# A change to a kernel

A Trainium2 kernel in raw Bass. Each change is traced through the code before it is run; then its result is given, and at the end why.

## The inputs

From the reference program:

~~~python
kernel_name = 'mk_perceiver_d2_seqx_r2_3d34b5'
~~~

The reference program's inputs, by name, type and shape:

~~~text
x: float32 [8, 64, 512]
ctx_1024: float32 [8, 1601, 512]
L0_xattn_q_w: float32 [512, 512]
L0_xattn_q_b: float32 [512]
L0_xattn_k_w: float32 [512, 512]
L0_xattn_k_b: float32 [512]
L0_xattn_v_w: float32 [512, 512]
L0_xattn_v_b: float32 [512]
L0_xattn_o_w: float32 [512, 512]
L0_xattn_o_b: float32 [512]
L0_attn_Wq: float32 [512, 1024]
L0_attn_Wk: float32 [512, 1024]
L0_attn_Wv: float32 [512, 1024]
L0_attn_Wo: float32 [1024, 512]
L0_attn_bo: float32 [512]
L0_ffn_w_gate: float32 [1408, 512]
L0_ffn_w_up: float32 [1408, 512]
L0_ffn_w_down: float32 [512, 1408]
L1_xattn_Wq: float32 [512, 512]
L1_xattn_bq: float32 [512]
L1_xattn_Wk: float32 [512, 512]
L1_xattn_bk: float32 [512]
L1_xattn_Wv: float32 [512, 512]
L1_xattn_bv: float32 [512]
L1_xattn_Wo: float32 [512, 512]
L1_xattn_bo: float32 [512]
L1_xattn_rel_k_table: float32 [65, 32]
L1_xattn_rel_v_table: float32 [65, 32]
L1_attn_ln1_g: float32 [512]
L1_attn_ln1_b: float32 [512]
L1_attn_ln2_g: float32 [512]
L1_attn_ln2_b: float32 [512]
L1_attn_time_decay: float32 [512]
L1_attn_time_first: float32 [512]
L1_attn_time_mix_k: float32 [512]
L1_attn_time_mix_v: float32 [512]
L1_attn_time_mix_r: float32 [512]
L1_attn_att_Wk: float32 [512, 512]
L1_attn_att_Wv: float32 [512, 512]
L1_attn_att_Wr: float32 [512, 512]
L1_attn_att_Wo: float32 [512, 512]
L1_attn_cm_k: float32 [512]
L1_attn_cm_r: float32 [512]
L1_attn_ffn_Wk: float32 [2048, 512]
L1_attn_ffn_Wr: float32 [512, 512]
L1_attn_ffn_Wv: float32 [512, 2048]
L1_ffn_Win: float32 [512, 64]
L1_ffn_bin_: float32 [64]
L1_ffn_W1: float32 [64, 16]
L1_ffn_b1: float32 [64, 16]
L1_ffn_W2: float32 [64, 16]
L1_ffn_b2: float32 [64]
L1_ffn_Wout: float32 [64, 512]
L1_ffn_bout: float32 [512]
~~~

## The kernel

This version passes the check below. Parts that the changes do not touch are left out, as marked.

~~~python
from contextlib import ExitStack
import numpy as np
import concourse.bass as bass
from concourse import mybir
from concourse.alu_op_type import AluOpType as ALU
ACT = mybir.ActivationFunctionType
AX = mybir.AxisListType
F32 = mybir.dt.float32
F32R = mybir.dt.float32r
U32 = mybir.dt.uint32
P = 128
B, SQ, D = 8, 64, 512
SK = 1601
TOK = B * SQ
NT = TOK // P
KC = D // P
NH = 16
# ... lines 18 to 39 left out
    def tensor(self, name, shape, dt=F32):
        t = self.nc.alloc_sbuf_tensor_at(name, shape, dt, offset=self.at)
        self.placed[name] = (self.at, shape)
        self.at += -(-4 * int(np.prod(shape[1:])) // 32) * 32
        return t
# ... lines 45 to 78 left out
    def tensor(self, pe, t, bank, src, ident):
        pe.wait_ge(self.tile_ready, t + 1)
        for c in range(KC):
            last = self.nc.tensor.transpose(bank[:, c * P:(c + 1) * P], src[:, t, c * P:(c + 1) * P], ident)
        last.then_inc(self.transposed, 1)
# ... lines 84 to 86 left out
def linear_to_tokens(nc, bank, xt, t, w, n0, n1, chunks=KC):
    for c in range(chunks):
        last = nc.tensor.matmul(bank[:, 0:n1 - n0], xt[:, c, t * P:(t + 1) * P], w[:, c, n0:n1],
                                start=(c == 0), stop=(c == chunks - 1))
    return last
def linear_to_features(nc, bank, w, g, xt, chunks=KC):
    for c in range(chunks):
        last = nc.tensor.matmul(bank, w[:, c, g * P:(g + 1) * P], xt[:, c, :], start=(c == 0), stop=(c == chunks - 1))
    return last
class Queries:
    def __init__(self, nc, s, turned, ready):
        self.nc, self.s, self.turned, self.ready = nc, s, turned, ready
    def scalar(self, act, t):
        act.wait_ge(self.turned, t + 1)
        for h in range(4):
            rows = slice(32 * h, 32 * h + 32)
            for b in range(2):
                self.nc.scalar.copy(self.s.BQ[rows, h // 2:HP:2, 2 * t + b, (h % 2) * SQ:(h % 2 + 1) * SQ],
                                    self.s.bank(4 + t)[rows, :].rearrange("p (g b q) -> p g b q", g=KC, b=2)[:, :, b, :]).then_inc(self.ready, 1)
    def tensor(self, pe, t):
        pe.wait_ge(self.ready, 8 * (t + 1))
def local_projections(nc, sem, s):
    with ExitStack() as ctx:
# ... lines 110 to 124 left out
        S = {n: sem("b1_" + n) for n in "x_hi x_lo k_hi k_lo v_hi v_lo q_hi q_lo xt_hi xt_lo".split()}
# ... lines 126 to 131 left out
        bank = s.bank
# ... lines 133 to 141 left out
        queries = Queries(nc, s, qt_ps, sem("bq0_in"))
        block = ctx.enter_context(nc.Block())
        @block.sync
        def _(sp):
            sp.dma_start(kvx[:], s.dram["ctx64"]).then_inc(l_ctx, 16)
            sp.dma_start(w0k[:], s.dram["w0k"]).then_inc(l_wk, 16)
            sp.dma_start(s.X[:], s.dram["x"]).then_inc(l_x, 16)
# ... lines 149 to 152 left out
            sp.dma_start(s.mask[:], s.dram["mask"]).then_inc(l_const, 16)
# ... lines 154 to 158 left out
        def _(pe):
# ... lines 160 to 173 left out
            def project(dst, x_hi, x_lo, n, t):
                return split_product(nc, dst, ((lambda c: x_hi[:, c, tile(t)], lambda c: x_lo[:, c, tile(t)]),
                                               (lambda c: hi[n][:, c, :], lambda c: lo[n][:, c, :])))
            pe.wait_ge(S["v_lo"], KC)
            for t in range(NT):
                project(bank(4 + t), hi["x"], lo["x"], "v", t).then_inc(kv_ps, 1)
# ... lines 180 to 184 left out
            for t in range(NT):
                pe.wait_ge(S["xt_lo"], t + 1)
                pe.wait_ge(kv_out, NT + t + 1)
                project(bank(4 + t), xt_hi, s.xt_lo, "q", t).then_inc(q_ps, 1)
# ... lines 189 to 191 left out
                for g in range(KC):
                    last = nc.tensor.transpose(bank(t)[:, g * P:(g + 1) * P], rk[:, t, g * P:(g + 1) * P], s.ident[:])
                last.then_inc(kt_ps, 1)
            for t in range(NT):
                pe.wait_ge(q_roped, t + 1)
                for g in range(KC):
                    last = nc.tensor.transpose(bank(4 + t)[:, g * P:(g + 1) * P], rq[:, t, g * P:(g + 1) * P], s.ident[:])
                last.then_inc(qt_ps, 1)
        @block.scalar
        def _(act):
            for n, loaded in (("x", l_ctx), ("k", l_wk), ("v", l_wv), ("q", l_wq)):
                act.wait_ge(loaded, 16)
                for c in range(KC):
                    nc.scalar.copy(hi[n][:, c], whole[n][:, c]).then_inc(S[n + "_hi"], 1)
            for t in range(NT):
                act.wait_ge(nm.transposed, t + 1)
                nc.scalar.copy(xt_hi[:, :, t * P:(t + 1) * P], bank(t).rearrange("p (c n) -> p c n", c=KC)).then_inc(S["xt_hi"], 1)
            for t in range(NT):
                act.wait_ge(kt_ps, t + 1)
                nc.scalar.copy(s.KT[:, 0:KC, t * P:(t + 1) * P],
                               bank(t).rearrange("p (g n) -> p g n", g=KC)).then_inc(kq_in, 1)
            act.wait_ge(bq_zero, 1)
            queries.scalar(act, 0)
        @block.gpsimd
        def _(pool):
            ch = Chain(pool, pl)
            ch.link(nc.gpsimd.memset(s.half[:], -0.5))
            nc.gpsimd.memset(s.BQ[:], 0.0).then_inc(bq_zero, 1)
            for t in range(NT):
                nm.pool(pool, t)
            pool.wait_ge(l_const, 16 * 7)
            for t in range(NT):
                pool.wait_ge(kv_out, t + 1)
                rotate(nc.gpsimd, ch, yk, rk, tk, t).then_inc(k_roped, 1)
                pool.wait_ge(k_roped, t + 1)
        @block.vector
        def _(dve):
            ch = Chain(dve, dv)
            def rest(n):
                for c in range(KC):
                    dve.wait_ge(S[n + "_hi"], c + 1)
                    nc.vector.tensor_tensor(lo[n][:, c], whole[n][:, c], hi[n][:, c].bitcast(F32), ALU.subtract).then_inc(S[n + "_lo"], 1)
            rest("x"), rest("k")
            dve.wait_ge(l_x, 16)
            nm.vector(dve, ch, s.X, s.XN)
            rest("v")
            dve.wait_ge(l_kb, 16)
            for t in range(NT):
                dve.wait_ge(kv_ps, t + 1)
                nc.vector.tensor_tensor(yk[:, t, :], bank(t), s.bias["kb"][:], ALU.add).then_inc(kv_out, 1)
            rest("q")
            dve.wait_ge(l_const, 16 * 7)
            for t in range(NT):
                dve.wait_ge(kv_ps, NT + t + 1)
                nc.vector.tensor_tensor(s.V[:, t, 0:D], bank(4 + t), s.bias["vb"][:], ALU.add).then_inc(kv_out, 1)
            for t in range(NT):
                dve.wait_ge(S["xt_hi"], t + 1)
                nc.vector.tensor_tensor(s.xt_lo[:, :, t * P:(t + 1) * P], bank(t).rearrange("p (c n) -> p c n", c=KC),
                                        xt_hi[:, :, t * P:(t + 1) * P].bitcast(F32), ALU.subtract).then_inc(S["xt_lo"], 1)
            for t in range(NT):
                dve.wait_ge(q_ps, t + 1)
                nc.vector.tensor_tensor(yq[:, t, :], bank(4 + t), s.bias["qb"][:], ALU.add).then_inc(q_out, 1)
                dve.wait_ge(q_out, t + 1)
                rotate(nc.vector, ch, yq, rq, tq, t).then_inc(q_roped, 1)
                dve.wait_ge(q_roped, t + 1)
    return queries
def small_attention(nc, sem, s, name, dh, scale, mask, w_out, out_bias, prefetch, at, nm, pt_at=None, beside=None, queries=None):
    with ExitStack() as ctx:
        m = Region(nc, at)
        sb = lambda n, shape: m.tensor(name + n, shape)
        per = P // dh
        groups = NH // per
        pairs_in_group = per // 2
        sc = s.XN[:].rearrange("p a n -> p (a n)").rearrange("p (t b h k) -> p t b h k", t=2, b=2, h=HP)
        pr = s.XT[:].rearrange("p a n -> p (a n)").rearrange("p (t h b k) -> p t h b k", t=2, h=HP, b=2)
        pT = (Region(nc, pt_at) if pt_at else m).tensor(name + "pT", [P, 2, HP, P])
        oT = sb("oT", [P, groups, TOK])
        mx, sm = sb("mx", [P, 2, 2, HP]), sb("sm", [P, 2, 2, HP])
        assert m.at <= nc.sbuf_usable_end
        s_ps, s_free, shifted, exped, p_ready = (sem(name + n) for n in ("s_ps", "s_free", "shifted", "exped", "p_ready"))
# ... lines 272 to 277 stand in the diff
            for n, dst, src in prefetch:
                sp.dma_start(dst, src).then_inc(s.loaded[n], 16)
        @block.tensor
        def _(pe):
# ... lines 282 to 292 stand in the diff
            def values(t):
# ... lines 294 to 301 stand in the diff
                pe.wait_ge(pt_out, t + 1)
                if t >= 1:
                    pe.wait_ge(o_out, t)
                for b in range(2):
                    for h in range(NH):
                        g, r = h // per, h % per * dh
                        last = nc.tensor.matmul(bank(4 + b)[r:r + dh, g * SQ:(g + 1) * SQ],
                                                s.V[b * SQ:(b + 1) * SQ, t, h * dh:(h + 1) * dh],
                                                pT[b * SQ:(b + 1) * SQ, t % 2, h // 2, h % 2 * SQ:(h % 2 + 1) * SQ],
                                                start=True, stop=True)
# ... lines 312 to 344 stand in the diff
                    dve.wait_ge(s_free, t + 1)
                    both = sc[:, t % 2]
                ch.link(nc.vector.tensor_reduce(mx[:, t % 2], both, AX.X, ALU.max))
                last = nc.vector.tensor_tensor(sc[:, t % 2], both, mx[:, t % 2].unsqueeze(3).broadcast_to([P, 2, HP, SQ]),
                                               ALU.subtract)
                last.then_inc(shifted, 1)
            def weigh(t):
                dve.wait_ge(exped, t + 1)
                ch.link(nc.vector.tensor_reduce(sm[:, t % 2], sc[:, t % 2], AX.X, ALU.add))
                ch.link(nc.vector.reciprocal(sm[:, t % 2], sm[:, t % 2]))
                if t >= 2:
                    dve.wait_ge(pt_ps, t - 1)
                nc.vector.tensor_tensor(pr[:, t % 2].rearrange("p h b k -> p b h k"), sc[:, t % 2],
                                        sm[:, t % 2].unsqueeze(3).broadcast_to([P, 2, HP, SQ]),
                                        ALU.mult).then_inc(p_ready, 1)
# ... lines 360 to 375 stand in the diff
            residual(NT - 1)
            nm.apply(dve, NT - 1, s.X, s.XN)
        @block.scalar
        def _(act):
            def exponentials(t):
                act.wait_ge(shifted, t + 1)
                nc.scalar.activation(sc[:, t % 2], sc[:, t % 2], ACT.Exp, scale=scale).then_inc(exped, 1)
            if queries:
                for t in range(1, NT):
                    queries.scalar(act, t)
            exponentials(0)
            for t in range(NT):
                if t + 1 < NT:
                    exponentials(t + 1)
                act.wait_ge(pt_ps, t + 1)
# ... lines 391 to 397 stand in the diff
                if beside:
                    beside.scalar(act, 2)
        @block.gpsimd
        def _(pool):
            for t in range(NT):
                nc.gpsimd.tensor_tensor(s.X[:, t, :], s.X[:, t, :], s.bias[out_bias][:], ALU.add).then_inc(xb_ready, 1)
            for t in range(NT):
                nm.pool(pool, t)
def split_product(nc, bank, parts, chunks=KC):
    (w_hi, w_lo), (x_hi, x_lo) = parts
    k = 0
    for w, x in ((w_hi, x_hi), (w_lo, x_hi), (w_hi, x_lo)):
        for c in range(chunks):
            last = nc.tensor.matmul(bank, w(c), x(c), start=(k == 0), stop=(k == 3 * chunks - 1))
            k += 1
    return last
GATE_GROUPS = ((0, 4), (4, 8), (8, IC))
GATE_ROWS = 4
WU_AHEAD = 5
class GateRounding:
    GRIDS = 4
    def __init__(self, nc, sem, s):
        self.nc, self.s, self.wg = nc, s, s.w["wg"]
        self.grids = Region(nc, s.xn_at).tensor("gate_grid", [P, self.GRIDS, D])
        self.loaded = [sem(f"gate_loaded{g}") for g in range(len(GATE_GROUPS))]
        self.divided, self.sized, self.added, self.rounded = (
            sem("gate_" + n) for n in ("divided", "sized", "added", "rounded"))
    def scale_of(self, r):
        return self.s.gate_scale[:, r].unsqueeze(2).broadcast_to([P, D // BLOCK, BLOCK])
    def load(self, sp):
        for g, (a, b) in enumerate(GATE_GROUPS):
            sp.dma_start(self.wg[:, a:b], self.s.dram["wg"][:, a:b]).then_inc(self.loaded[g], 16)
    def scales_of(self, dve, ch, g):
        v, (a, b) = self.nc.vector, GATE_GROUPS[g]
        dve.wait_ge(self.loaded[g], 16)
        for r in range(a, b):
            ch.add(v.tensor_reduce(self.s.gate_scale[:, r], blocks(self.wg[:, r]), AX.X, ALU.max, apply_absolute_value=True))
        ch.sync()
        sc, inv = self.s.gate_scale[:, a:b], self.s.gate_inverse[:, 0:b - a]
        ch.link(v.tensor_scalar(sc, sc, float(np.float32(1 / 6)), 1e-12, ALU.mult, ALU.max))
        ch.link(v.reciprocal(inv, sc))
        ch.link(v.tensor_scalar(inv, inv, -(1.0 - 2.0 ** -23), None, ALU.mult))
    def divide(self, dve, *rows):
        for r in rows:
            a = next(a for a, b in GATE_GROUPS if a <= r < b)
            inv = self.s.gate_inverse[:, r - a].unsqueeze(2).broadcast_to([P, D // BLOCK, BLOCK])
            self.nc.vector.tensor_tensor(blocks(self.wg[:, r]), blocks(self.wg[:, r]), inv, ALU.mult).then_inc(self.divided, 1)
    def size(self, act, r):
        act.wait_ge(self.divided, r + 1)
        if r >= self.GRIDS:
            act.wait_ge(self.rounded, r - self.GRIDS + 1)
        self.nc.scalar.activation(self.grids[:, r % self.GRIDS], self.wg[:, r], ACT.Abs, scale=WeightRounding.GRID).then_inc(self.sized, 1)
    def add(self, dve, *rows):
        for r in rows:
            q, grid = self.wg[:, r], self.grids[:, r % self.GRIDS]
            dve.wait_ge(self.sized, r + 1)
            self.nc.vector.scalar_tensor_tensor(q, grid, WeightRounding.GRID, q, ALU.max, ALU.add).then_inc(self.added, 1)
    def subtract(self, dve, *rows):
        for r in rows:
            q, grid = self.wg[:, r], self.grids[:, r % self.GRIDS]
            dve.wait_ge(self.added, r + 1)
            self.nc.vector.scalar_tensor_tensor(q, grid, WeightRounding.GRID, q, ALU.max, ALU.subtract).then_inc(self.rounded, 1)
    def join(self, dve, *rows):
        for r in rows:
            dve.wait_ge(self.rounded, r + 1)
            self.nc.vector.tensor_tensor(blocks(self.wg[:, r]), blocks(self.wg[:, r]), self.scale_of(r), ALU.mult)
def self_projections(nc, sem, s, nm):
    with ExitStack() as ctx:
        bq_zero = sem("bq1_zero")
        names = "k_ps k_out q_ps q_out v_ps v_out xt_hi xt_lo k_hi k_lo q_hi q_lo v_hi v_lo dve_step"
        S = {n: sem("b3_" + n) for n in names.split()}
        bank = s.bank
        m = Region(nc, s.tail)
        wk_hi, wq_hi = m.tensor("w1k_hi", [P, KC, 2 * D], F32R), m.tensor("w1q_hi", [P, KC, 2 * D], F32R)
        wv_hi = wk_hi
        xt_hi = Region(nc, s.bias_at).tensor("xt1_hi", [P, KC, TOK], F32R)
        xt_lo = s.xt_lo
        whole = {n: s.w["w1" + n] for n in "kqv"}
        hi = {"k": wk_hi, "q": wq_hi, "v": wv_hi}
        lo = {n: s.kept.rounded("w1" + n) for n in "kqv"}
# ... lines 478 to 492 left out
        def _(pool):
            nc.gpsimd.memset(s.BQ[:], 0.0).then_inc(bq_zero, 1)
# ... lines 495 to 515 left out
        def _(act):
# ... lines 517 to 534 left out
            for g in range(HP):
                rounded("v", g)
                act.wait_ge(S["q_ps"], g + 1)
                for h in range(2):
                    rows = slice(64 * h, 64 * h + 64)
                    nc.scalar.copy(s.BQ[rows, g, :, h * SQ:(h + 1) * SQ],
# ... lines 541 to 588 left out
class Fp4:
# ... lines 590 to 599 left out
    def divide(self, dve, ch, n, x):
# ... lines 601 to 603 left out
        ch.link(v.tensor_reduce(sc, x, AX.X, ALU.max, apply_absolute_value=True))
# ... lines 605 to 626 left out
class WeightRounding:
# ... lines 628 to 644 left out
    def vector(self, dve, ch, count):
        v = self.nc.vector
        for n in range(self.started, min(self.started + count, self.CHUNKS), 2):
# ... lines 648 to 652 left out
            for k in range(2):
                ch.add(v.tensor_reduce(self.scale_of(n + k), self.chunk(n + k), AX.X, ALU.max, apply_absolute_value=True))
# ... lines 655 to 689 left out
def fp4_layer(nc, sem, s, nm, after):
# ... lines 691 to 709 left out
    g_ps, u_ps, silu_done, h_done, y_ps, x_done = (sem("b5_" + n) for n in ("g_ps", "u_ps", "silu", "h_done", "y_ps", "x_done"))
    bank = s.bank
# ... lines 712 to 724 left out
    groups = [([w[:, r, c * P:(c + 1) * P] for c in range(KC)], wT[:, :, r * P:(r + 1) * P])
              for w, wT in ((wg, wgT), (wu, wuT)) for r in range(IC)]
    WEIGHTS = len(groups)
    ends = []
    for name, j, _ in chunks:
        if name == "x":
            groups.append(([s.XN[:, j, c * P:(c + 1) * P] for c in range(KC)], s.XT[:, :, j * P:(j + 1) * P]))
        else:
            w, wT = (wd, wdT) if name == "d" else (h, hT)
            groups += [([w[:, j, c * P:(c + 1) * P] for c in range(c0, min(c0 + 4, IC))],
                        wT[:, c0:min(c0 + 4, IC), j * P:(j + 1) * P]) for c0 in range(0, IC, 4)]
        ends.append(len(groups))
# ... lines 737 to 745 left out
    with nc.Block() as block:
# ... lines 747 to 758 left out
        def _(dve):
            ch = Chain(dve, dv)
            def divide(n):
# ... lines 762 to 764 left out
                elif name == "d":
# ... lines 766 to 782 left out
            def residual(t):
                dve.wait_ge(y_ps, t + 1)
                nc.vector.tensor_tensor(s.X[:, t, :], s.X[:, t, :], bank(6 + t % 2), ALU.add).then_inc(x_done, 1)
                dve.wait_ge(x_done, t + 1)
                after.moments(ch, t, s.X)
            whole(X0)
            for k in by_vector:
                to = groups[k][1]
# ... lines 791 to 795 left out
            divide(H0 + 2), product(10), complete(H0 + 2), product(11), divide(H0 + 3), residual(0), complete(H0 + 3), residual(1)
            for t in range(2, NT):
                after.apply(dve, t - 2, s.X, s.XN)
                residual(t)
            for t in range(2, NT):
                after.apply(dve, t, s.X, s.XN)
        @block.scalar
        def _(act):
            def empty(ks):
                for k in ks:
                    to = groups[k][1]
# ... lines 807 to 821 left out
        def _(pe):
# ... lines 823 to 827 left out
            def turn(ks):
                for k in ks:
                    if k >= 2:
                        wait_copied(pe, k - 2)
                    for c, src in enumerate(groups[k][0]):
# ... lines 833 to 835 left out
            for kind, k in ORDER:
# ... lines 837 to 839 left out
                elif kind == "gu":
# ... lines 841 to 846 left out
                    linear_to_tokens(nc, bank(2 + k % 2), s.XT, t, wgT, a, b).then_inc(g_ps, 1)
                    linear_to_tokens(nc, bank(4 + k % 2), s.XT, t, wuT, a, b).then_inc(u_ps, 1)
                elif kind == "down":
                    pe.wait_ge(turned_out, copied_by_scalar(ends[H0 + k]))
                    if k >= 2:
                        pe.wait_ge(x_done, k - 1)
                    linear_to_tokens(nc, bank(6 + k % 2), hT, k, wdT, 0, D, IC).then_inc(y_ps, 1)
# ... lines 854 to 939 left out
def cross_attention(nc, sem, s, nm, after, after2):
    rel_scr = nc.dram_tensor("rel_scr", [B, PAIRS, P, SKEW], F32, kind="Internal").ap()
    p_scr = nc.dram_tensor("p_scr", [PAIRS, P, SKEW], F32, kind="Internal").ap()
    bank = s.bank
# ... lines 944 to 976 left out
    names = ("l_small zeroed p_zeroed one_set q_ps q_out v_hi v_lo k_hi k_lo dve_step bias_ready relk_ready "
             "split_hi split_lo k_ps v_ps k_out_act k_out_dve v_out rel_ps rel_out_act rel_out_dve "
             "s_ps corrected s_out peaked exped t_ps et_out pv_done r_ps r_out inverted normed e_stored near_loaded "
             "biased y_ps added").split()
    S = {n: sem("x_" + n) for n in names}
# ... lines 982 to 987 left out
    def wait_copied(eng, unit):
        if unit[0] == "v":
            eng.wait_ge(S["v_out"], V_NTH[unit])
        elif on_dve(unit):
# ... lines 992 to 1000 left out
    def wait_k_free(eng, b, c):
        if c == NCH - 1:
            eng.wait_ge(S["s_ps"], len(S_JOBS) * b + 4)
        elif b >= 1:
# ... lines 1005 to 1035 left out
    with nc.Block() as block:
# ... lines 1037 to 1075 left out
        def _(pool):
# ... lines 1077 to 1090 left out
            for t in range(NT):
                nc.gpsimd.tensor_tensor(s.X[:, t, :], s.X[:, t, :], s.b3o[:], ALU.add).then_inc(S["biased"], 1)
# ... lines 1093 to 1096 left out
        def _(pe):
# ... lines 1098 to 1145 left out
            def scores(b, job):
                c, o = S_JOBS[job]
                n = keys_of_chunk(c)[1]
                if o == 0:
                    for g in range(KC):
                        wait_copied(pe, ("k", (b * NCH + c), b, c, g))
                if b == 0 and job == 0:
                    pe.wait_ge(S["rel_out_act"], 2 * B)
                    pe.wait_ge(S["rel_out_dve"], 2 * B)
                else:
                    pe.wait_ge(S["s_out"], 4 * (b * len(S_JOBS) + job))
                for gg in range(2):
                    for r in range(4):
                        rows = slice(32 * r, 32 * r + 32)
                        last = nc.tensor.matmul(bank(r)[64 * gg:64 * gg + 64, 0:n], qT[rows, 2 * o + gg, b * SQ:(b + 1) * SQ],
                                                K[c][rows, 2 * o + gg, 0:n], start=True, stop=True)
                last.then_inc(S["s_ps"], 1)
# ... lines 1163 to 1183 left out
            def weigh(b, kt):
                pe.wait_ge(S["et_out"], T_GROUPS * b + 2 * kt + 2)
                if kt == 0:
                    pe.wait_ge(S["normed"], b)
                end = kt == KT_TILES
                if not end:
                    pe.wait_ge(S["v_out"], b * KT_TILES + kt + 1)
                n = EDGE if end else keys_of_tile(kt)[1]
                for o in range(OCT):
                    for gg in range(2):
                        for r in range(4):
                            g = 2 * o + gg
                            h = 4 * g + r
                            value = relv[:, 0:DH] if end else V[0:n, (b * KT_TILES + kt) % V_RING, h * DH:(h + 1) * DH]
                            last = nc.tensor.matmul(bank(BANK_O)[32 * r:32 * r + 32, g * SQ:(g + 1) * SQ], value,
                                                    ET[0:n, (2 * kt + o) % ET_RING, r * P + gg * SQ:r * P + (gg + 1) * SQ],
                                                    start=(kt == 0 and g == 0), stop=end, skip_group_check=True)
                last.then_inc(S["pv_done"], 1)
# ... lines 1202 to 1212 left out
            def output(t):
# ... lines 1214 to 1218 left out
                linear_to_tokens(nc, bank(2 + t % 2), s.YT, t, s.w3o, 0, D).then_inc(S["y_ps"], 1)
            for p, ba, items in PERIODS:
                for kind, k in items:
# ... lines 1222 to 1225 left out
                    elif kind == "s":
                        scores(p, k)
                    elif kind == "t":
                        turn(ba, k)
                    elif kind == "p":
                        weigh(ba, k)
                    elif kind == "r":
                        spread_inverse(ba, k)
                    elif kind == "o":
                        output(k)
        @block.scalar
        def _(act):
# ... lines 1238 to 1285 left out
            for p, ba, items in PERIODS:
                for kind, k in items:
# ... lines 1288 to 1293 left out
                    elif kind == "t":
                        turned(ba, k)
                    elif kind == "s" and k == len(S_JOBS) - 1:
                        exponentials(p)
                    elif kind == "r":
                        inverse_copy(ba, k)
        @block.vector
        def _(dve):
# ... lines 1302 to 1344 left out
            def score_copies(b, job):
# ... lines 1346 to 1350 left out
                if c == 0:
                    dve.wait_ge(corr_loaded, 16 * PAIRS * (b + 1))
                    dve.wait_ge(S["e_stored"], 32 * b)
                    first = s.PS[:, 0:4, 0:EDGE]
# ... lines 1355 to 1366 left out
                if job == len(S_JOBS) - 1:
                    dve.wait_ge(S["s_out"], 4 * (b + 1) * len(S_JOBS))
                    ch.link(v.tensor_reduce(peak[:], tops[:], AX.X, ALU.max))
# ... lines 1370 to 1380 left out
            def add_output(t):
                dve.wait_ge(S["biased"], t + 1)
                dve.wait_ge(S["y_ps"], t + 1)
                v.tensor_tensor(s.X[:, t, :], s.X[:, t, :], bank(2 + t % 2), ALU.add).then_inc(S["added"], 1)
            def norms(t):
                dve.wait_ge(S["added"], t + 1)
                after.moments(ch, t, s.X)
                dve.wait_ge(S["v_ps"], len(V_NTH))
                after.apply(dve, t, s.X, s.x0)
# ... lines 1390 to 1392 left out
            for p, ba, items in PERIODS:
                for kind, k in items:
                    if kind == "u" and k % 2:
# ... lines 1396 to 1398 left out
                        elif on_dve(unit):
# ... lines 1400 to 1402 left out
                    elif kind == "s":
                        score_copies(p, k)
                    elif kind == "t" and k == 6:
                        invert(ba)
                    elif kind == "o":
                        add_output(k)
                    elif kind == "l":
                        norms(k)
                    elif kind == "norm":
# ... lines 1412 to 1424 left out
def cross_output(nc, sem, s, nm, nm2):
    last = NT - 1
    dv = sem("b8_dve_step")
    y_ps, x_done = (sem("b8_" + n) for n in ("y_ps", "x_done"))
    out = s.bank(4)
    with nc.Block() as block:
# ... lines 1431 to 1434 left out
        def _(pe):
            linear_to_tokens(nc, out, s.YT, last, s.w3o, 0, D).then_inc(y_ps, 1)
# ... lines 1437 to 1441 left out
        def _(dve):
            ch = Chain(dve, dv)
            dve.wait_ge(y_ps, 1)
            nc.vector.tensor_tensor(s.X[:, last, :], s.X[:, last, :], out, ALU.add).then_inc(x_done, 1)
            dve.wait_ge(x_done, 1)
            nm.moments(ch, last, s.X)
            nm.apply(dve, last, s.X, s.x0)
# ... lines 1449 to 1459 left out
    def tensor(self, pe, nm):
        s = self.s
        pe.wait_ge(nm.tile_ready, NT)
        for c in range(KC):
            for t in range(NT):
                last = self.nc.tensor.transpose(s.bank(c)[:, t * P:(t + 1) * P], s.XN[:, t, c * P:(c + 1) * P], s.ident[:])
            last.then_inc(self.turned, 1)
# ... lines 1467 to 1483 left out
def time_mix(nc, sem, s, nm, after):
# ... lines 1485 to 1501 left out
    names = ("mixed k_ps v_ps r_ps k_in v_in gate_in pads dve_step decay_exp biases top_done rectified "
             "exps num_pool den_part num_part den_ps num_ps inverted gated y_ps x_done").split()
    S = {n: sem("b9_" + n) for n in names}
    bank = s.bank
    row = lambda ap: ap.rearrange("p b q -> p (b q)")
    with nc.Block() as block:
        @block.tensor
        def _(pe):
# ... lines 1510 to 1549 left out
            for c in range(KC):
                pe.wait_ge(S["gated"], c + 1)
                for t in range(NT):
                    last = nc.tensor.matmul(bank(t), gate[:, c].rearrange("p b q -> p (b q)")[:, t * P:(t + 1) * P], w["awo"][:, c, :],
                                            start=(c == 0), stop=(c == KC - 1))
                    if c == KC - 1:
                        last.then_inc(S["y_ps"], 1)
# ... lines 1557 to 1594 left out
        def _(dve):
# ... lines 1596 to 1631 left out
            for t in range(NT):
                dve.wait_ge(S["y_ps"], t + 1)
                v.tensor_tensor(s.x0[:, t, :], s.x0[:, t, :], bank(t), ALU.add).then_inc(S["x_done"], 1)
                dve.wait_ge(S["x_done"], t + 1)
# ... lines 1636 to 1639 left out
def channel_mix(nc, sem, s, nm, after):
# ... lines 1641 to 1658 left out
    S = {n: sem("b10_" + n) for n in ("l_v mixed k_hi k_lo x_hi x_lo h_ps relu squared h_hi h_lo one v_split r_ps gate_in kv_ps "
                                      "x_sum x_done dve_step").split()}
    bank = s.bank
    flat = lambda x: x.rearrange("p c b q -> p c (b q)")
    AHEAD = 4
    with nc.Block() as block:
# ... lines 1665 to 1671 left out
        def _(pool):
# ... lines 1673 to 1680 left out
            for t in range(NT):
                nc.gpsimd.tensor_tensor(s.X[:, t, :], s.X[:, t, :], s.x0[:, t, :], ALU.add).then_inc(S["x_sum"], 1)
# ... lines 1683 to 1750 left out
        def _(dve):
# ... lines 1752 to 1774 left out
            for t in range(NT):
# ... lines 1776 to 1780 left out
                v.tensor_tensor(s.X[:, t, :], s.X[:, t, :], out, ALU.add).then_inc(S["x_done"], 1)
                dve.wait_ge(S["x_done"], t + 1)
                after.moments(ch, t, s.X)
                after.apply(dve, t, s.X, s.XN)
def kan_layer(nc, sem, s, nm):
# ... lines 1786 to 1792 left out
    S = {n: sem("b11_" + n) for n in "u_ps unit inner acc xb y_ps x_done stored".split()}
    bank = s.bank
    with nc.Block() as block:
        @block.sync
        def _(sp):
            for t in range(NT):
                sp.wait_ge(S["x_done"], t + 1)
                sp.dma_start(s.out[:, t, :], s.X[:, t, :]).then_inc(S["stored"], 16)
            sp.wait_ge(S["stored"], 16 * NT)
        @block.gpsimd
        def _(pool):
            pool.wait_ge(loaded, 64)
            for t in range(NT):
                nc.gpsimd.tensor_tensor(s.X[:, t, :], s.X[:, t, :], bout[:], ALU.add).then_inc(S["xb"], 1)
        @block.tensor
        def _(pe):
# ... lines 1809 to 1814 left out
            for t in range(NT):
                nc.tensor.matmul(bank(t), acc[:, t * P:(t + 1) * P], wout[:], start=True, stop=True).then_inc(S["y_ps"], 1)
# ... lines 1817 to 1828 left out
        def _(dve):
# ... lines 1830 to 1837 left out
            for t in range(NT):
                dve.wait_ge(S["xb"], t + 1)
                dve.wait_ge(S["y_ps"], t + 1)
                nc.vector.tensor_tensor(s.X[:, t, :], s.X[:, t, :], bank(t), ALU.add).then_inc(S["x_done"], 1)
class Shared:
    pass
def perceiver_kernel(nc, dram, out):
    s = Shared()
    s.dram, s.out = dram, out
    with ExitStack() as kept:
        sem = lambda name: kept.enter_context(nc.semaphore(name))
        s.PS = kept.enter_context(nc.psum_tensor("PS", [P, 8, D], F32))
        s.bank = lambda i: s.PS[:, i, :]
        m = Region(nc, nc.sbuf_base)
        s.X = m.tensor("X", [P, NT, D])
# ... lines 1853 to 1869 left out
        s.mask = m.tensor("mask", [P, SQ])
        s.KT, s.V = m.tensor("KT", [P, HP, TOK]), m.tensor("V", [P, NT, 2 * D])
        s.BQ = m.tensor("BQ", [P, HP, B, P])
# ... lines 1873 to 1883 left out
        with nc.cleanup_on_exit():
            queries = local_projections(nc, step, s)
            small_attention(nc, step, s, "a0_", 32, 32 ** -0.5, True, "w0o", "ob", [(n, s.w[n][:], dram[n]) for n in ("w1k", "w1q", "w1v")],
                            s.tail, n1, queries=queries)
# ... lines 1888 to 1901 left out
def layouts(i):
# ... lines 1903 to 1907 left out
    a = {
# ... lines 1909 to 1912 left out
        "mask": np.where(np.arange(SQ)[None, :] <= q[:, None], 0.0, -1e30).astype(np.float32),
# ... lines 1914 to 1963 left out
~~~

## The check

Each version is built for the chip and then run in the instruction-level simulator with its race detector on. The run must end, and the outputs must be finite and agree with the reference within bounds. A version can fail by a data race, a semaphore race, a deadlock, NaN or inf, wrong values, a read of memory that it has not written, or a refusal by the build. The simulator fills memory that was never written with NaN and refuses most reads of bytes that still belong to an earlier tile.

## Change 1, to the kernel above

~~~diff
--- before.py
+++ after.py
@@ -272,6 +272,8 @@
         pt_ps, pt_out, o_ps, o_out, y_ps, x_done = (sem(name + n) for n in ("pt_ps", "pt_out", "o_ps", "o_out", "y_ps", "x_done"))
         xb_ready, dv = sem(name + "xb_ready"), sem(name + "dve_step")
         bank = s.bank
+        score_bank = lambda t: 2 * (t % 2)
+        y_bank = lambda t: t
         block = ctx.enter_context(nc.Block())
         @block.sync
         def _(sp):
@@ -282,11 +284,11 @@
             def scores(t):
                 if queries:
                     queries.tensor(pe, t)
-                if t >= 1:
-                    pe.wait_ge(s_free if mask else shifted, t)
+                if t >= 2:
+                    pe.wait_ge(s_free if mask else shifted, t - 1)
                 for b in range(2):
                     for hp in range(HP):
-                        last = nc.tensor.matmul(bank(b)[:, hp * SQ:(hp + 1) * SQ], s.BQ[:, hp, 2 * t + b, :],
+                        last = nc.tensor.matmul(bank(score_bank(t) + b)[:, hp * SQ:(hp + 1) * SQ], s.BQ[:, hp, 2 * t + b, :],
                                                 s.KT[:, hp // pairs_in_group, (2 * t + b) * SQ:(2 * t + b + 1) * SQ],
                                                 start=True, stop=True)
                 last.then_inc(s_ps, 1)
@@ -294,8 +296,10 @@
                 pe.wait_ge(p_ready, t + 1)
                 if t >= 1:
                     pe.wait_ge(pt_out, t)
+                elif queries:
+                    queries.tensor(pe, NT - 1)
                 for hp in range(HP):
-                    last = nc.tensor.transpose(bank(2 + hp // 4)[:, hp % 4 * P:(hp % 4 + 1) * P],
+                    last = nc.tensor.transpose(bank(6 + hp // 4)[:, hp % 4 * P:(hp % 4 + 1) * P],
                                                pr[:, t % 2, hp, :, :].rearrange("p b k -> p (b k)"), s.ident[:])
                 last.then_inc(pt_ps, 1)
             def context(t):
@@ -312,33 +316,25 @@
                 last.then_inc(o_ps, 1)
             def project(t):
                 pe.wait_ge(o_out, t + 1)
-                if t >= 2:
-                    pe.wait_ge(x_done, t - 1)
-                linear_to_tokens(nc, bank(6 + t % 2), oT, t, s.w[w_out], 0, D, groups).then_inc(y_ps, 1)
+                pe.wait_ge(s_free if mask else shifted, 3 + t // 2)
+                linear_to_tokens(nc, bank(y_bank(t)), oT, t, s.w[w_out], 0, D, groups).then_inc(y_ps, 1)
             pe.wait_ge(s.loaded[w_out], 16)
-            scores(0)
-            for t in range(NT):
-                if t + 1 < NT:
-                    scores(t + 1)
-                if t >= 1:
-                    project(t - 1)
-                values(t)
-                context(t)
-            project(NT - 1)
+            scores(0), scores(1), values(0), scores(2), context(0), values(1), scores(3), context(1), project(0)
+            values(2), context(2), project(1), values(3), project(2), context(3), project(3)
         @block.vector
         def _(dve):
             ch = Chain(dve, dv)
             def residual(t):
                 dve.wait_ge(xb_ready, NT)
                 dve.wait_ge(y_ps, t + 1)
-                nc.vector.tensor_tensor(s.X[:, t, :], bank(6 + t % 2), s.X[:, t, :], ALU.add).then_inc(x_done, 1)
+                nc.vector.tensor_tensor(s.X[:, t, :], bank(y_bank(t)), s.X[:, t, :], ALU.add).then_inc(x_done, 1)
                 dve.wait_ge(x_done, t + 1)
                 nm.moments(ch, t, s.X)
             def soften(t):
                 if t >= 2:
                     dve.wait_ge(exped, t - 1)
                 dve.wait_ge(s_ps, t + 1)
-                both = s.PS[:, 0:2, :].rearrange("p b (h k) -> p b h k", k=SQ)
+                both = s.PS[:, score_bank(t):score_bank(t) + 2, :].rearrange("p b (h k) -> p b h k", k=SQ)
                 if mask:
                     m = s.mask[:].unsqueeze(1).unsqueeze(1).broadcast_to([P, 2, HP, SQ])
                     nc.vector.tensor_tensor(sc[:, t % 2], both, m, ALU.add).then_inc(s_free, 1)
@@ -360,16 +356,11 @@
             def other(count):
                 if beside:
                     beside.vector(dve, ch, count)
-            soften(0)
-            for t in range(NT):
-                weigh(t)
-                if t + 1 < NT:
-                    soften(t + 1)
-                other(2)
-                if t >= 1:
-                    residual(t - 1)
+            soften(0), soften(1), weigh(0), other(2), soften(2), weigh(1), other(2), soften(3), weigh(2), other(2)
+            residual(0), weigh(3), other(2), residual(1)
             if beside:
                 beside.finish(dve, ch)
+            residual(2)
             dve.wait_ge(p_ready, NT)
             for t in range(NT - 1):
                 nm.apply(dve, t, s.X, s.XN)
@@ -391,7 +382,7 @@
                 if t >= 2:
                     act.wait_ge(o_ps, t - 1)
                 nc.scalar.copy(pT[:, t % 2].rearrange("p h n -> p (h n)"),
-                               s.PS[:, 2:4, :].rearrange("p b n -> p (b n)")).then_inc(pt_out, 1)
+                               s.PS[:, 6:8, :].rearrange("p b n -> p (b n)")).then_inc(pt_out, 1)
                 act.wait_ge(o_ps, t + 1)
                 nc.scalar.copy(oT[:, :, t * P:(t + 1) * P].rearrange("p g (b q) -> p b g q", b=2),
                                s.PS[:, 4:6, 0:groups * SQ].rearrange("p b (g q) -> p b g q", q=SQ)).then_inc(o_out, 1)
~~~

### Trace

1. The diff, hunk by hunk.
- Hunk 1 adds `score_bank(t) = 2*(t%2)` and `y_bank(t) = t`.
- Hunk 2: scores go to banks 0,1 (t even) or 2,3 (t odd). The reuse wait becomes `t - 1` from t=2.
- Hunk 3: `values` writes banks 6,7 instead of 2,3, and `values(0)` gains `queries.tensor(pe, NT - 1)`.
- Hunk 4: `project` writes bank t. The `x_done` wait is removed and `s_free`/`shifted >= 3 + t // 2` added. The PE order is unrolled.
- Hunk 5: `residual` reads bank t, and `soften` reads the two score banks.
- Hunk 6: the DVE order is unrolled, and `residual(2)` moves after `beside.finish`.
- Hunk 7: the ACT copy into `pT` reads banks 6,7.

2. Bank map.
- scores: t0 {0,1}, t1 {2,3}, t2 {0,1}, t3 {2,3}.
- values {6,7}, context {4,5}, project 0,1,2,3.
- `s.PS[:, score_bank(t):score_bank(t) + 2, :]` is [P,2,512], viewed as 2x8x64, the same shape as before.
- PE writes PSUM and ACT and DVE read it, all legal. Each DVE instruction keeps one PSUM input.

3. Does `values(0)` overwrite query transposes still unread? `queries.scalar(act, t)` reads `bank(4 + t)`, so t=2 reads bank 6 and t=3 reads bank 7, both inside this block. Each t gives 4*2 = 8 increments of `ready`. `queries.tensor(pe, 3)` waits for 32, so all four tiles have been copied. The wait precedes the first transpose into 6,7, and `context(0)` into 4,5 comes later on PE. No conflict arises there. ACT runs those copies before `exponentials(0)` and they need only `turned`, so this wait cannot block on anything in the new order.

4. Does `scores(1)` in banks 2,3 hit leftovers? Those banks last held the K transposes, which ACT copied before `queries.scalar(act, 0)`. `scores(0)` waits for `ready >= 8`, and ACT is a strict FIFO. The DVE reads of banks 0-3 for `xt_lo` feed later steps (`S["xt_lo"]`, q projection, `rq`, then the transposes behind `qt_ps`). They therefore precede `ready` too. What stood in these banks before the second call is in left-out lines.

5. Reuse of score banks. `scores(2)` waits for `s_free >= 1`, which is `soften(0)`'s masked add having read banks 0,1. `scores(3)` waits for 2, which is `soften(1)`. Without the mask, `shifted` stands after both PSUM reads. The counts match the two-step distance.

6. Project banks.
- `project(0)` and `project(1)` wait for 3, so `soften(2)` has finished with banks 0,1.
- `project(2)` and `project(3)` wait for 4, so `soften(3)` has finished with 2,3.
- The removed block carried `x_done >= t - 1`, which guarded the reuse of bank 6 + t%2. Each y bank is now written once, so nothing is left for it to guard.
- While DVE runs `residual(0)` on bank 0, PE may write 1, 4-7 and 2, never 0. `residual(t)` waits for `y_ps >= t + 1`, so it never overlaps its own producer.

7. Banks 6,7 between PE and ACT: `values(t)` waits for `pt_out >= t` from t=1, and the copy waits for `pt_ps >= t + 1`. Banks 4,5: `context(t)` waits for `o_out >= t`. Both pairs are unchanged and suit the new order.

8. The new DVE order places `weigh(0)` directly before `soften(2)` when `beside` is None. `weigh(0)`'s multiply reads `sc[:, 0]`, and `soften(2)` writes it. Is that write-after-read ordered without trusting the queue? `soften(2)` waits for `s_ps >= 3`. PE raises that in `scores(2)`, issued after `values(0)`, which waited for `p_ready >= 1`, the increment on that same multiply. The order is closed through PE. Likewise `soften(3)` waits for `s_ps >= 4`; `scores(3)` follows `values(1)`, which waits for `p_ready >= 2`. ACT's `exponentials(0)` and `(1)` on the same slots are closed by `dve.wait_ge(exped, t - 1)`.

9. Small buffers. `mx[:, 0]` is rewritten in `soften(2)` after `soften(0)`'s subtract (`shifted` 1, then `exped` 1, waited for). `sm[:, 0]` is rewritten in `weigh(2)` after `weigh(0)`'s multiply, already closed by step 8. `pr[:, 0]` in `weigh(2)` waits for `pt_ps >= 1`, and in `weigh(3)` slot 1 waits for 2. `pT` slots wait for `o_ps >= t - 1`. These hold.

10. Deadlock by hand, start.
- PE: s_ps 1,2. DVE: soften 0,1, so s_free and shifted reach 2. ACT: exped 1,2, then waits for `pt_ps >= 1`.
- DVE `weigh(0)`: p_ready 1. PE `values(0)`: pt_ps 1; `scores(2)`: s_ps 3. ACT: pt_out 1. PE `context(0)`: o_ps 1. ACT: o_out 1, then `exponentials(2)` needs shifted 3.
- DVE `soften(2)` gives shifted 3, and `weigh(1)` gives p_ready 2. PE `values(1)`: pt_ps 2; `scores(3)`: s_ps 4. ACT: exped 3, pt_out 2. PE `context(1)`: pt_out 2, o_out 1, both met.

11. Middle and end.
- `project(0)`: o_out 1, s_free 3, met; y_ps 1. DVE `soften(3)`: shifted 4; `weigh(2)`: exped 3, p_ready 3.
- PE `values(2)`: pt_out 2; pt_ps 3. ACT had exp(3), then pt_out 3. `context(2)`: o_out 2. `project(1)`: y_ps 2.
- DVE `residual(0)` needs y_ps 1, which PE gives before `values(2)`, so `weigh(3)` is reached: p_ready 4.
- PE `values(3)`: pt_ps 4. `project(2)` needs o_out 3, which follows `context(2)`, and s_free 4. `context(3)` needs pt_out 4 and o_out 3. `project(3)` needs o_out 4. ACT never waits for a residual, so the chain ends.

12. `beside`: `other(2)` still runs four times, and ACT still calls `beside.scalar(act, 2)` once per t. If `other` number n waits for ACT's call number n, is it reachable? Number 1 needs `context(0)`, behind `scores(2)` with s_free 1. Number 2 needs soften(2), weigh(1), and `scores(3)` with s_free 2. Number 3 needs soften(3), weigh(2), and `project(0)` with s_free 3. Number 4 needs weigh(3) and `project(2)` with s_free 4. Every one precedes its `other` on DVE. `finish` before `residual(2)` waits for no y product in any printed line; its body is left out.

13. XN aliases `sc`, and `nm.apply` writes XN. All weighs come before it, and `dve.wait_ge(p_ready, NT)` stays before the first apply. Moments run in order t = 0,1,2,3, as `nm.pool` expects. Without `beside`, `residual(1)` and `residual(2)` are adjacent but each has its `x_done` wait; the moments body is left out.

14. Accumulation groups: each `project` group owns a whole bank, and its first matmul has start set, clearing only bits of a bank whose scores have been read. `linear_to_tokens` writes 512 fp32 = 2 KiB, one bank.

15. Weighing. No fault was met. The riskiest new accesses are `values(0)` into banks 6,7, closed by `queries.tensor(pe, NT - 1)`, and `soften(2)` over `sc[:, 0]`, closed by `s_ps >= 3` behind `p_ready >= 1`. Remaining doubt lies in the unseen `beside` and norm bodies. The forecast is that the version will pass.

Verdict before the run: it passes the check (chance of passing: 90 in 100).

### Result

The version passed the check. It also gave the right result on a Trainium2 chip.

## Why change 1 passed

A near version failed with a data race:

~~~text
PsumBankConflict: PSUM bank conflict (core 0): PE WRITE(PS) and the earlier Activation READ(PS) both use PSUM bank 6, partitions 0-31, and nothing orders them: the earlier instruction is Activation instruction #42 and engine PE is only synchronized with Activation instructions through #40.
Prior Instruction I-963 : ACT TensorCopy out=[dt.float32@BQ_70_set+640:[[8192, 32], [2048, 4], [1, 64]]] in=[dt.float32@PS_set+3136:[[4096, 32], [128, 4], [1, 64]]]  update:S[bq0_in]++1
[cut]
~~~

From that version to this one:

~~~diff
--- before.py
+++ after.py
@@ -273,6 +273,6 @@
         xb_ready, dv = sem(name + "xb_ready"), sem(name + "dve_step")
         bank = s.bank
-        score_bank = lambda t: 6 * (t % 2)
-        y_bank = lambda t: score_bank(t // 2) + t % 2
+        score_bank = lambda t: 2 * (t % 2)
+        y_bank = lambda t: t
         block = ctx.enter_context(nc.Block())
         @block.sync
@@ -297,6 +297,8 @@
                 if t >= 1:
                     pe.wait_ge(pt_out, t)
+                elif queries:
+                    queries.tensor(pe, NT - 1)
                 for hp in range(HP):
-                    last = nc.tensor.transpose(bank(2 + hp // 4)[:, hp % 4 * P:(hp % 4 + 1) * P],
+                    last = nc.tensor.transpose(bank(6 + hp // 4)[:, hp % 4 * P:(hp % 4 + 1) * P],
                                                pr[:, t % 2, hp, :, :].rearrange("p b k -> p (b k)"), s.ident[:])
                 last.then_inc(pt_ps, 1)
@@ -381,5 +383,5 @@
                     act.wait_ge(o_ps, t - 1)
                 nc.scalar.copy(pT[:, t % 2].rearrange("p h n -> p (h n)"),
-                               s.PS[:, 2:4, :].rearrange("p b n -> p (b n)")).then_inc(pt_out, 1)
+                               s.PS[:, 6:8, :].rearrange("p b n -> p (b n)")).then_inc(pt_out, 1)
                 act.wait_ge(o_ps, t + 1)
                 nc.scalar.copy(oT[:, :, t * P:(t + 1) * P].rearrange("p g (b q) -> p b g q", b=2),
~~~

The place that could most easily break is the move into banks 6 and 7. They still hold the query transposes of tiles 2 and 3, which ACT copies with `queries.scalar(act, t)` from `s.bank(4 + t)` inside this block. In the passing version the first PE write there is `values(0)`. It first runs `queries.tensor(pe, NT - 1)`, which is `pe.wait_ge(self.ready, 8 * (t + 1))` with value 32, so all four tiles have been read.

The near version had `score_bank = lambda t: 6 * (t % 2)`, so `scores(1)` wrote banks 6 and 7 after waiting only for 16. The message names an ACT copy with input offset 3136 = 6 * 512 + 64 and output offset 640 = 5 * 128. That is tile 2, b = 1, rows 0-31, the 18th increment of `bq0_in`. PE was synchronized only through #40, two copies earlier, which matches 16. The PE instruction is not named; `scores(1)` is the likely one.

The message states the deciding rule, and the PSUM page of the Trainium skill has it too: two engines' accesses to one bank and quadrant must be ordered. With `2 * (t % 2)`, `scores(1)` uses banks 2 and 3, whose K transposes ACT copied earlier.

The trace in hindsight. The forecast was right. Step 3 decided it: 4 * 2 increments per tile, 32 for four tiles, awaited before the first write to bank 6 or 7.

Step 6 is false in one detail: during `residual(0)` "PE may write 1, 4-7 and 2". Bank 2 cannot be written then. `project(2)` follows `values(3)`, which waits for `p_ready` 4 from `weigh(3)`, and DVE issues that after `residual(0)`. The conclusion that bank 0 is safe stands. Step 1 also miscounts the hunks: the diff has six, and the `residual` and `soften` edits that it calls hunk 5 stand in hunk 4; nothing later rests on that.

Step 4 left the banks before the second call to left-out lines. Steps 12 and 13 rested on the unprinted `beside`, moments and `nm.pool` bodies. The passing check settles these doubts for the simulator, and the chip run gave the right result.

To carry over. When a PSUM bank map is moved, list every bank still being read by copies left from the previous phase, and compare the semaphore value awaited before the first new write with the number of the last such copy.
